# A change to a kernel

A Trainium2 kernel in raw Bass. Each change is traced through the code before it is run; then its result is given, and at the end why.

## The kernel

This version passes the check below. Parts that the changes do not touch are left out, as marked.

~~~python
import concourse.bass as bass
from concourse import mybir
from contextlib import ExitStack
def fsmn_ternary_layer(nc, x_in, W1_in, b1_in, W2_in, b2_in, mw_in, w_in, alpha_in, bias_in,
                       ident_in, tapsum_in, out):
    f32 = mybir.dt.float32
    f32r = mybir.dt.float32r
    ALU = mybir.AluOpType
    ACT = mybir.ActivationFunctionType
    AX = mybir.AxisListType
    B, S, D = x_in.shape
    TAPS = mw_in.shape[0] - 1
    P = 128
    KH = D // P
    TILES = B * S // P
    CH = 4
    N = CH * P
    CHUNKS = TILES // CH
    CPB = CHUNKS // B
    L = 32
    Q = P // L
    NB = S // L
    LAGS = (TAPS + L - 2) // L + 1
    LEAD = LAGS - 1
    G = KH * L
    GS = 4
    SLOTS = 4
    USES = G // GS // SLOTS
    RUN = LAGS * L
    WROW = P
    assert L - 1 + RUN <= WROW
    C_TAPS, C_TAIL, C_SUM, C_MW0, C_B1, C_ALL = 0, TAPS, 2 * TAPS, 2 * TAPS + 1, 2 * TAPS + 2, 2 * TAPS + 3
    EPS = 1e-5
    WARM = 16
    FIRST = 3
    THRESH = 0.7 / (D * D)
    x_dram = x_in.rearrange("b (t p) c -> p (b t) c", p=P)
    out_dram = out.rearrange("b (t p) c -> p (b t) c", p=P)
    taps_dram = nc.dram_tensor("padded_taps", [Q, G, WROW], f32, kind="Internal")
    ctx = ExitStack()
    with ctx:
        def sb(name, shape, dt=f32):
            return ctx.enter_context(nc.sbuf_tensor(name, shape, dt))
        def sem(name):
            return ctx.enter_context(nc.semaphore(name))
        x = sb("x", [P, TILES, D])
        p = sb("p", [P, G, B, LEAD + NB])
        runs = sb("runs", [P, G, RUN])
        T = [sb(f"T{s}", [P, GS, LAGS, Q, L]) for s in range(SLOTS)]
        y = sb("y", [P, G, B * NB])
        yT0 = p[:, 0:L, :, :].rearrange("p g b n -> p (g b n)")[:, 0:B * S]
        yT1 = [sb(f"yT1_{j}", [P, N]) for j in range(2)]
        xn = [sb(f"xn{j}", [P, CH, D]) for j in range(2)]
        hi = [[sb(f"hi{j}{h}", [P, N], f32r) for h in range(KH)] for j in range(2)]
        lo = [[sb(f"lo{j}{h}", [P, N], f32r) for h in range(KH)] for j in range(2)]
        ffn = [sb(f"ffn{u}", [P, 2 * D]) for u in range(2)]
        stats = [sb(f"stats{j}", [P, CH, 6]) for j in range(2)]
        meanvar = [sb(f"meanvar{j}", [P, CH, 2]) for j in range(2)]
# ... lines 59 to 66 left out
        ones = sb("ones", [P, P])
        tapsum = sb("tapsum", [TAPS + 2, C_ALL])
        mw = sb("mw", [TAPS + 2, D])
        W1 = sb("W1", [P, KH, D])
        W2 = sb("W2", [P, KH, D])
        W1h, W1l = sb("W1h", [P, KH, D], f32r), sb("W1l", [P, KH, D], f32r)
        W2h, W2l = sb("W2h", [P, KH, D], f32r), sb("W2l", [P, KH, D], f32r)
        w, tern = (ffn[u][:, :].rearrange("p (h d) -> p h d", h=KH) for u in range(2))
        wneg = yT1[0][:, :].rearrange("p (h d) -> p h d", h=KH)
        wabs = sb("wabs", [P, 1])
        warm = sb("warm", [P, 1])
        wT = sb("wT", [P, KH, D], f32r)
        delta = sb("delta", [P, 2])
        alpha = sb("alpha", [P, 1])
        biases = sb("biases", [P, 2, D])
        taps = sb("taps", [P, KH, C_ALL])
        wpad = sb("wpad", [P, KH, WROW])
        xsums = sb("xsums", [P, KH, CHUNKS])
        xsum = sb("xsum", [P, KH, B])
# ... lines 86 to 88 left out
        constT = sb("constT", [P, KH, B, P])
        tail = sb("tail", [P, KH, TAPS])
        biasrow = sb("biasrow", [P, D])
        rows = sb("rows", [P, B, D])
        edge = sb("edge", [TAPS, D])
        def bank(name):
            return ctx.enter_context(nc.psum_tensor(name, [P, N], f32))
        xT_ps = [bank(f"xT_ps{h}") for h in range(KH)]
        pT_ps = [bank(f"pT_ps{h}") for h in range(KH)]
        o_ps = [bank(f"o_ps{u}") for u in range(2)]
        y_ps = [bank(f"y_ps{u}") for u in range(2)]
# ... lines 100 to 105 left out
        zeroed = sem("zeroed")
# ... lines 107 to 110 left out
        runs_loaded = sem("runs_loaded")
        T_built = [sem(f"T_built{s}") for s in range(SLOTS)]
        stats_done, agg_done, var_done, std_done = sem("stats_done"), sem("agg_done"), sem("var_done"), sem("std_done")
        rinv_done, newt_done, newt2_done, rstd_done = sem("rinv_done"), sem("newt_done"), sem("newt2_done"), sem("rstd_done")
# ... lines 115 to 119 left out
        pT_mm = [sem(f"pT_mm{h}") for h in range(KH)]
        p_done = [sem(f"p_done{h}") for h in range(KH)]
        o_mm = [sem(f"o_mm{u}") for u in range(2)]
        o_taken = [sem(f"o_taken{u}") for u in range(2)]
        ffn_added = [sem(f"ffn_added{u}") for u in range(2)]
        xsum_done, total_mm, const_a, const_done = sem("xsum_done"), sem("total_mm"), sem("const_a"), sem("const_done")
        constT_done, tail_done, rows_mm, edge_mm = sem("constT_done"), sem("tail_done"), sem("rows_mm"), sem("edge_mm")
        biasrow_done, rows_done, edge_done, rows_added, edge_added = (
            sem("biasrow_done"), sem("rows_done"), sem("edge_done"), sem("rows_added"), sem("edge_added"))
        y_mm = [sem(f"y_mm{u}") for u in range(2)]
        y_done = [sem(f"y_done{u}") for u in range(2)]
        first_half_used = sem("first_half_used")
        yT0_done, yT1_done = sem("yT0_done"), sem("yT1_done")
        yhi_done = [sem(f"yhi_done{h}") for h in range(KH)]
        ylo_done = [sem(f"ylo_done{h}") for h in range(KH)]
        out_done = [sem(f"out_done{u}") for u in range(2)]
        out_stored = sem("out_stored")
        ds = bass.ds
        chunk_tiles = lambda k, first=0, count=CH: ds(k * CH + first, count)
        turn = lambda k: k + 2
        block = ctx.enter_context(nc.Block())
        def build_T(engine, s, q, use):
            rows_q = slice(q * L, (q + 1) * L)
            engine.tensor_copy(T[s][rows_q, :, :, q, :],
                               runs[rows_q, ds(use * (SLOTS * GS) + s * GS, GS), :].rearrange("p g (l j) -> p g l j", j=L)
                               ).then_inc(T_built[s], 1)
        @block.sync
        def _(sp):
            def load_x(k):
                sp.dma_start(x[:, k * CH:(k + 1) * CH, :], x_dram[:, k * CH:(k + 1) * CH, :]).then_inc(x_loaded[k], 16)
            for u in range(2):
                sp.dma_start(x[:, 2 * u:2 * u + 2, :], x_dram[:, 2 * u:2 * u + 2, :]).then_inc(x0_loaded[u], 16)
            sp.dma_start(W1[:, :, :], W1_in.rearrange("(h p) c -> p h c", p=P)).then_inc(W1_loaded, 16)
            sp.dma_start(ident[:, :], ident_in).then_inc(ident_loaded, 16)
            load_x(1)
            sp.dma_start(w, w_in.rearrange("(h p) d -> p h d", p=P)).then_inc(w_loaded, 16)
            sp.dma_start(mw[0:TAPS + 1, :], mw_in).then_inc(mw_loaded, 16)
            sp.dma_start(mw[TAPS + 1:TAPS + 2, :], b1_in.rearrange("(a c) -> a c", a=1)).then_inc(mw_loaded, 16)
            sp.dma_start(tapsum[:, :], tapsum_in).then_inc(mw_loaded, 16)
            load_x(2)
            sp.dma_start(alpha[:, :], alpha_in.partition_broadcast(P)).then_inc(small_loaded, 16)
            sp.dma_start(biases[:, 0, :], b2_in.partition_broadcast(P)).then_inc(small_loaded, 16)
            sp.dma_start(biases[:, 1, :], bias_in.partition_broadcast(P)).then_inc(small_loaded, 16)
            for k in range(3, CHUNKS // 2):
                load_x(k)
            sp.wait_ge(wpad_done, 1)
            for q in range(Q):
                sp.dma_start(taps_dram[q, :, :].rearrange("(h r) x -> r h x", h=KH),
                             wpad[q * L:(q + 1) * L, :, :]).then_inc(taps_stored, 16)
            for k in range(CHUNKS // 2, CHUNKS):
                load_x(k)
            sp.wait_ge(taps_stored, 16 * Q)
            for q in range(Q):
                sp.dma_start(runs[q * L:(q + 1) * L, :, :],
                             bass.AP(tensor=taps_dram, offset=q * G * WROW, ap=[[1, L], [WROW, G], [1, RUN]])
                             ).then_inc(runs_loaded, 16)
            sp.dma_start(W2[:, :, :], W2_in.rearrange("(h p) c -> p h c", p=P)).then_inc(W2_loaded, 16)
            def store(k, u):
                sp.wait_ge(out_done[u], k + 1)
                sp.dma_start(out_dram[:, chunk_tiles(k, 2 * u, 2), :], x[:, chunk_tiles(k, 2 * u, 2), :]
                             ).then_inc(out_stored, 16)
            with sp.Fori(0, CHUNKS - 1) as k:
                for u in range(2):
                    store(k, u)
            store(CHUNKS - 1, 0)
            for t in range(2):
                sp.wait_ge(out_done[1], CHUNKS + t)
                sp.dma_start(out_dram[:, TILES - 2 + t, :], x[:, TILES - 2 + t, :]).then_inc(out_stored, 16)
            sp.wait_ge(out_stored, 16 * (2 * CHUNKS + 1))
        @block.gpsimd
        def _(pool):
            nc.gpsimd.memset(ones[:, :], 1.0).then_inc(zeroed, 1)
            nc.gpsimd.memset(wpad[:, :, :], 0.0).then_inc(zeroed, 1)
            nc.gpsimd.memset(p[:, :, :, 0:LEAD], 0.0).then_inc(zeroed, 1)
            for s in range(SLOTS):
                if s == SLOTS - 1:
                    pool.wait_ge(W1h_done, 1)
                    nc.gpsimd.tensor_tensor(W1l[:, :, :], W1[:, :, :], W1h[:, :, :].bitcast(f32),
                                            ALU.subtract).then_inc(W1l_done, 1)
                nc.gpsimd.memset(T[s][:, :, :, :, :], 0.0).then_inc(zeroed, 1)
            pool.wait_ge(delta_done, 2)
            nc.gpsimd.tensor_scalar(wneg, w, delta[:, 1:2], None, ALU.is_lt).then_inc(wneg_done, 1)
            pool.wait_ge(zeroed, 2)
            pool.wait_ge(taps_done, 1)
            nc.gpsimd.tensor_copy(wpad[:, :, L - 1:L - 1 + TAPS], taps[:, :, 0:TAPS]).then_inc(wpad_done, 1)
            pool.wait_ge(small_loaded, 16 * 3)
            nc.gpsimd.tensor_tensor(biasrow[:, :], biases[:, 0, :], biases[:, 1, :], ALU.add).then_inc(biasrow_done, 1)
            def add_ffn(k):
                for u in range(2):
                    pool.wait_ge(o_taken[u], k + 1)
                    at = x[:, chunk_tiles(k, 2 * u, 2), :]
                    nc.gpsimd.tensor_tensor(at, at, ffn[u][:, :].rearrange("p (t c) -> p t c", t=2),
                                            ALU.add).then_inc(ffn_added[u], 1)
            with pool.Fori(0, CHUNKS - 1) as k:
                add_ffn(k)
            pool.wait_ge(rows_done, 1)
            for b in range(B):
                with pool.Fori(0, 2 * CPB) as k:
                    at = x[:, ds(k * 2 + b * (2 * 2 * CPB), 2), :]
                    pool.wait_ge(ffn_added[1], CHUNKS - 1)
                    nc.gpsimd.tensor_tensor(at, at, rows[:, b:b + 1, :].to_broadcast([P, 2, D]),
                                            ALU.add).then_inc(rows_added, 1)
            pool.wait_ge(edge_done, 1)
            pool.wait_ge(rows_added, 2 * CHUNKS)
            for b in range(B):
                at = x[0:TAPS, b * CPB * CH, :]
                if b:
                    pool.wait_ge(edge_added, b)
                nc.gpsimd.tensor_tensor(at, at, edge[:, :], ALU.add).then_inc(edge_added, 1)
            add_ffn(CHUNKS - 1)
            def y_low(k, j):
                pool.wait_ge(yhi_done[0], k + 1)
                nc.gpsimd.tensor_tensor(lo[j][0][:, :], yT0[:, ds(k * N, N)], hi[j][0][:, :].bitcast(f32),
                                        ALU.subtract).then_inc(ylo_done[0], 1)
            with pool.Fori(0, CHUNKS // 2) as i:
                for j in range(2):
                    y_low(2 * i + j, j)
        @block.scalar
        def _(act):
            def root(n, j, tiles=slice(0, CH)):
                act.wait_ge(var_done, n)
                nc.scalar.activation(std[j][:, tiles], var[j][:, tiles], ACT.Sqrt).then_inc(std_done, 1)
            def normalise_tile(k, j, t):
                return nc.scalar.activation(xn[j][:, t, :], x[:, k * CH + t, :], ACT.Identity,
                                            bias=shift[j][:, t:t + 1], scale=rstd[j][:, t:t + 1])
            def normalise(k, j, reused):
                act.wait_ge(shift_done, turn(k))
                if reused:
                    act.wait_ge(xT_mm[KH - 1], k - 1)
                for t in range(CH):
                    last = normalise_tile(k, j, t)
                last.then_inc(xn_done, 1)
            def x_high(k, j, reused):
                for h in range(KH):
                    act.wait_ge(xT_mm[h], k + 1)
                    if reused and h == 0:
                        act.wait_ge(o_mm[1], k - 1)
                    nc.scalar.activation(hi[j][h][:, :], xT_ps[h][:, :], ACT.Copy,
                                         accum_out=xsums[:, h, ds(k, 1)]).then_inc(hi_done[h], 1)
            def take_ffn(k):
                for u in range(2):
                    act.wait_ge(o_mm[u], k + 1)
                    act.wait_ge(ffn_added[u], k)
                    nc.scalar.activation(ffn[u][:, :], o_ps[u][:, :], ACT.Copy,
                                         scale=alpha[:, 0:1]).then_inc(o_taken[u], 1)
            act.wait_ge(zeroed, 1)
            nc.scalar.activation(warm[:, :], ones[:, 0:1], ACT.Sqrt)
            root(1, 0, slice(0, 2))
            act.wait_ge(W1_loaded, 16)
            nc.scalar.activation(W1h[:, :, :], W1[:, :, :], ACT.Copy).then_inc(W1h_done, 1)
            root(2, 0, slice(2, CH))
            def normalise_first(k, j):
                act.wait_ge(shift_done, turn(k) if k else 1)
                if k >= 2:
                    act.wait_ge(xT_mm[KH - 1], k - 1)
                for t in range(2):
                    normalise_tile(k, j, t).then_inc(xn_first[0], 1)
            normalise_first(0, 0)
            act.wait_ge(w_loaded, 16)
            nc.scalar.activation(wneg, w, ACT.Abs, accum_out=wabs[:, 0:1]).then_inc(wabs_done, 1)
            x_high(0, 0, False)
            root(turn(1), 1)
            normalise_first(1, 1)
            x_high(1, 1, False)
            act.wait_ge(wT_mm, 1)
            nc.scalar.activation(wT[:, :, :], y_ps[1][:, :].rearrange("p (h o) -> p h o", h=KH),
                                 ACT.Copy).then_inc(wT_done, 1)
            root(turn(2), 0)
            normalise_first(2, 0)
            act.wait_ge(small_loaded, 16 * 3)
            take_ffn(0)
            def first_phase(k, j, more=2):
                if more >= 2:
                    root(turn(k + 2), j)
                if more >= 1:
                    x_high(k + 1, 1 - j, True)
                if more >= 2:
                    normalise(k + 2, j, True)
                take_ffn(k)
            first_phase(1, 1)
            with act.Fori(1, CHUNKS // 2 - 1) as i:
                for j in range(2):
                    first_phase(2 * i + j, j)
            first_phase(CHUNKS - 2, 0, more=1)
            act.wait_ge(W2_loaded, 16)
            nc.scalar.activation(W2h[:, :, :], W2[:, :, :], ACT.Copy).then_inc(W2h_done, 1)
            def take_y(i, s):
                act.wait_ge(y_mm[s % 2], i * (SLOTS // 2) + s // 2 + 1)
                nc.scalar.activation(y[:, ds(i * (SLOTS * GS) + s * GS, GS), :],
                                     y_ps[s % 2][:, :].rearrange("p (g n) -> p g n", g=GS),
                                     ACT.Copy).then_inc(y_done[s % 2], 1)
            def y_high_first(k, j):
                act.wait_ge(yT0_done, k + 1)
                nc.scalar.activation(hi[j][0][:, :], yT0[:, ds(k * N, N)], ACT.Copy).then_inc(yhi_done[0], 1)
            def y_high_second(k, j):
                act.wait_ge(yT1_done, k + 1)
                nc.scalar.activation(hi[j][1][:, :], yT1[j][:, :], ACT.Copy).then_inc(yhi_done[1], 1)
            with act.Fori(0, USES - 1) as i:
                for s in range(SLOTS):
                    take_y(i, s)
            take_ffn(CHUNKS - 1)
            for s in range(SLOTS):
                if s == 2:
                    for j in range(2):
                        act.wait_ge(o_mm[1], j + CHUNKS - 1)
                        y_high_first(j, j)
                take_y(USES - 1, s)
            for j in range(2):
                y_high_second(j, j)
            with act.Fori(1, CHUNKS // 2) as i:
                for j in range(2):
                    k = 2 * i + j
                    act.wait_ge(first_half_used, k - 1)
                    y_high_first(k, j)
                    act.wait_ge(o_mm[1], k + CHUNKS - 1)
                    y_high_second(k, j)
        @block.vector
        def _(dve):
            V = nc.vector
            def tile_statistics(k, j, tiles):
                for t in tiles:
                    V.bn_stats(stats[j][:, t, :], x[:, k * CH + t, :]).then_inc(stats_done, 1)
            def aggregate(k, j, tiles):
                dve.wait_ge(stats_done, k * CH + tiles[-1] + 1)
                for t in tiles:
                    last = V.bn_aggr(meanvar[j][:, t, :], stats[j][:, t, :])
                last.then_inc(agg_done, 1)
            def variance(n, j, tiles=slice(0, CH)):
                dve.wait_ge(agg_done, n)
                V.tensor_scalar(var[j][:, tiles], meanvar[j][:, tiles, 1], EPS, None, ALU.add).then_inc(var_done, 1)
            def statistics(k, j):
                dve.wait_ge(x_loaded[k], 16)
                tile_statistics(k, j, range(CH))
                aggregate(k, j, range(CH))
                variance(turn(k), j)
            def invert(n, j, tiles=slice(0, CH)):
                dve.wait_ge(std_done, n)
                V.reciprocal(rinv[j][:, tiles], std[j][:, tiles]).then_inc(rinv_done, 1)
            def newton_a(n, j, tiles=slice(0, CH)):
                dve.wait_ge(rinv_done, n)
                V.scalar_tensor_tensor(newt[j][:, tiles], rinv[j][:, tiles], -0.5, rinv[j][:, tiles],
                                       ALU.mult, ALU.mult).then_inc(newt_done, 1)
            def newton_b(n, j, tiles=slice(0, CH)):
                dve.wait_ge(newt_done, n)
                V.tensor_tensor(newt2[j][:, tiles], newt[j][:, tiles], var[j][:, tiles], ALU.mult).then_inc(newt2_done, 1)
            def newton_c(n, j, tiles=slice(0, CH)):
                dve.wait_ge(newt2_done, n)
                V.scalar_tensor_tensor(rstd[j][:, tiles], newt2[j][:, tiles], 1.5, rinv[j][:, tiles],
                                       ALU.add, ALU.mult).then_inc(rstd_done, 1)
            def shifts(n, j, tiles=slice(0, CH)):
                dve.wait_ge(rstd_done, n)
                V.scalar_tensor_tensor(shift[j][:, tiles], meanvar[j][:, tiles, 0], -1.0, rstd[j][:, tiles],
                                       ALU.mult, ALU.mult).then_inc(shift_done, 1)
            def x_low(k, j, h):
                dve.wait_ge(hi_done[h], k + 1)
                V.tensor_tensor(lo[j][h][:, :], xT_ps[h][:, :], hi[j][h][:, :].bitcast(f32),
                                ALU.subtract).then_inc(lo_done[h], 1)
            def to_filter_layout(k, h):
                dve.wait_ge(pT_mm[h], k + 1)
                dst = p[:, h * L:(h + 1) * L, ds(k // CPB, 1), ds((k % CPB) * (N // L) + LEAD, N // L)]
                V.transpose(dst.rearrange("p r b n -> p (b n) r"),
                            pT_ps[h][:, :].rearrange("p (n i) -> p n i", i=L)[:, :, ::-1]).then_inc(p_done[h], 1)
            def normalise_rest(k, j):
                dve.wait_ge(shift_done, turn(k))
                if k >= 2:
                    dve.wait_ge(xT_mm[KH - 1], k - 1)
                for t in range(2, CH):
                    V.tensor_scalar(xn[j][:, t, :], x[:, k * CH + t, :], rstd[j][:, t:t + 1], shift[j][:, t:t + 1],
                                    ALU.mult, ALU.add).then_inc(xn_first[1], 1)
            a, b = slice(0, 2), slice(2, CH)
            dve.wait_ge(x0_loaded[0], 16)
# ... lines 391 to 408 left out
            def invert_fully(k, j):
                invert(turn(k), j)
                newton_a(turn(k), j)
                newton_b(turn(k), j)
                newton_c(turn(k), j)
                shifts(turn(k), j)
            statistics(1, 1)
            dve.wait_ge(wsum_mm, 1)
            V.tensor_scalar(delta[:, 0:1], y_ps[1][:, 0:1], THRESH, None, ALU.mult).then_inc(delta_done, 1)
            V.tensor_scalar(delta[:, 1:2], y_ps[1][:, 0:1], -THRESH, None, ALU.mult).then_inc(delta_done, 1)
            x_low(0, 0, 0)
            x_low(0, 0, 1)
            invert_fully(1, 1)
            normalise_rest(1, 1)
            dve.wait_ge(taps_mm, 1)
            V.tensor_copy(taps[:, :, :], y_ps[0][:, 0:KH * C_ALL].rearrange("p (h c) -> p h c", h=KH)).then_inc(taps_done, 1)
            dve.wait_ge(wneg_done, 1)
            V.scalar_tensor_tensor(tern, w, delta[:, 0:1], wneg, ALU.is_gt, ALU.subtract).then_inc(tern_done, 1)
            to_filter_layout(0, 0)
            dve.wait_ge(x_loaded[2], 16)
# ... lines 429 to 437 left out
            def first_phase(k, j, more=2):
                if more >= 2:
                    statistics(k + 2, j)
                to_filter_layout(k, 0)
                if more >= 2:
                    invert(turn(k + 2), j)
                to_filter_layout(k, 1)
                if more >= 2:
                    newton_a(turn(k + 2), j)
                    newton_b(turn(k + 2), j)
                    newton_c(turn(k + 2), j)
                    shifts(turn(k + 2), j)
                if more >= 1:
                    x_low(k + 1, 1 - j, 0)
                    x_low(k + 1, 1 - j, 1)
            for k in range(1, CHUNKS - 2):
                first_phase(k, k % 2)
            dve.wait_ge(runs_loaded, 16 * Q)
            dve.wait_ge(zeroed, 3 + SLOTS)
            def build_slot(s, i):
                for q in range(Q):
                    build_T(V, s, q, i)
            build_slot(0, 0)
            first_phase(CHUNKS - 2, 0, more=1)
            build_slot(1, 0)
            V.tensor_reduce(xsum[:, :, :], xsums[:, :, :].rearrange("p h (b k) -> p h b k", b=B),
                            axis=AX.X, op=ALU.add).then_inc(xsum_done, 1)
            first_phase(CHUNKS - 1, 1, more=0)
            V.tensor_tensor(b1sum[:, :], taps[:, :, C_B1], taps[:, :, C_SUM], ALU.mult).then_inc(const_a, 1)
            for h in range(KH):
                last = V.tensor_scalar(tail[:, h, :], taps[:, h, C_TAIL:C_TAIL + TAPS], taps[:, h, C_B1:C_B1 + 1], None, ALU.mult)
            last.then_inc(tail_done, 1)
            dve.wait_ge(total_mm, 1)
            for h in range(KH):
                V.scalar_tensor_tensor(total[:, h, :], taps[:, h, C_B1:C_B1 + 1].to_broadcast([P, B]), float(S),
                                       xT_ps[0][:, B * h:B * h + B], ALU.mult, ALU.add).then_inc(const_a, 1)
            dve.wait_ge(const_a, 1 + KH)
            for h in range(KH):
                V.tensor_scalar(const[:, h, :], total[:, h, :], taps[:, h, C_MW0:C_MW0 + 1], b1sum[:, h:h + 1],
                                ALU.mult, ALU.add).then_inc(const_done, 1)
            dve.wait_ge(const_done, KH)
            V.tensor_copy(constT[:, :, :, :], const[:, :, :].unsqueeze(3).to_broadcast([P, KH, B, P])).then_inc(constT_done, 1)
            dve.wait_ge(rows_mm, 1)
            dve.wait_ge(biasrow_done, 1)
            for b in range(B):
                last = V.tensor_tensor(rows[:, b, :], xT_ps[1][:, b * D:(b + 1) * D], biasrow[:, :], ALU.add)
            last.then_inc(rows_done, 1)
            dve.wait_ge(edge_mm, 1)
            V.tensor_copy(edge[:, :], pT_ps[0][0:TAPS, 0:D]).then_inc(edge_done, 1)
            def from_filter_layout(dst, k, h):
                src = y[:, h * L:(h + 1) * L, ds(k * (N // L), N // L)].rearrange("p r n -> p n r")
                return V.transpose(dst.rearrange("p (n i) -> p n i", i=L), src)
            for s in range(2, SLOTS):
                build_slot(s, 0)
            def rebuild_slot(i, s):
                dve.wait_ge(y_mm[s % 2], (i - 1) * (SLOTS // 2) + s // 2 + 1)
                build_slot(s, i)
            assert USES // KH + 1 == USES - 1
            with dve.Fori(1, USES - 1) as i:
                for s in range(SLOTS):
                    rebuild_slot(i, s)
            dve.wait_ge(W2h_done, 1)
            V.tensor_tensor(W2l[:, :, :], W2[:, :, :], W2h[:, :, :].bitcast(f32), ALU.subtract).then_inc(W2l_done, 1)
            for u in range(2):
                dve.wait_ge(y_done[u], G // GS // KH // 2)
            for s in range(SLOTS):
                rebuild_slot(USES - 1, s)
                for k in range(s * CHUNKS // SLOTS, (s + 1) * CHUNKS // SLOTS):
                    from_filter_layout(yT0[:, ds(k * N, N)], k, 0).then_inc(yT0_done, 1)
            for u in range(2):
                dve.wait_ge(y_done[u], G // GS // 2)
            def y_transposed(k, j):
                if k >= 2:
                    dve.wait_ge(ylo_done[1], k - 1)
                from_filter_layout(yT1[j][:, :], k, 1).then_inc(yT1_done, 1)
            def y_low(k, j):
                dve.wait_ge(yhi_done[1], k + 1)
                V.tensor_tensor(lo[j][1][:, :], yT1[j][:, :], hi[j][1][:, :].bitcast(f32),
                                ALU.subtract).then_inc(ylo_done[1], 1)
            def finish(k, u):
                dve.wait_ge(o_mm[u], k + CHUNKS + 1)
                at = x[:, chunk_tiles(k, 2 * u, 2), :]
                V.tensor_tensor(at, out_ps[k % 2][u][:, :].rearrange("p (t c) -> p t c", t=2), at,
                                ALU.add).then_inc(out_done[u], 1)
            for k in range(2):
                y_transposed(k, k)
                y_low(k, k)
            y_transposed(2, 0)
            dve.wait_ge(rows_added, 2 * CHUNKS)
            dve.wait_ge(edge_added, B)
            for k in range(CHUNKS - 1):
                finish(k, 0)
                if k + 3 < CHUNKS:
                    y_transposed(k + 3, (k + 3) % 2)
                finish(k, 1)
                if k + 2 < CHUNKS:
                    y_low(k + 2, k % 2)
            for u in range(2):
                dve.wait_ge(ffn_added[u], CHUNKS)
            finish(CHUNKS - 1, 0)
            for t in range(2):
                dve.wait_ge(o_mm[1], 2 * CHUNKS + t)
                at = x[:, TILES - 2 + t, :]
                V.tensor_tensor(at, last_ps[:, :] if t else out_ps[(CHUNKS - 1) % 2][1][:, 0:D], at,
                                ALU.add).then_inc(out_done[1], 1)
        @block.tensor
        def _(pe):
            mm = nc.tensor.matmul
            def transposes(k, j):
                pe.wait_ge(xn_done, k - FIRST + 1)
                for h in range(KH):
                    pe.wait_ge(lo_done[h], k)
                    for t in range(CH):
                        last = nc.tensor.transpose(xT_ps[h][:, t * P:(t + 1) * P], xn[j][:, t, h * P:(h + 1) * P], ident[:, :])
                    last.then_inc(xT_mm[h], 1)
            def project(k, j, halves=range(KH)):
                for h in halves:
                    pe.wait_ge(p_done[h], k)
                    hs = slice(h * P, (h + 1) * P)
                    for d in range(KH):
                        if h == 0:
                            pe.wait_ge(hi_done[d], k + 1)
                        mm(pT_ps[h][:, :], W1h[:, d, hs], hi[j][d][:, :], start=(d == 0), stop=False)
                        mm(pT_ps[h][:, :], W1l[:, d, hs], hi[j][d][:, :], start=False, stop=False)
                    for d in range(KH):
                        if h == 0:
                            pe.wait_ge(lo_done[d], k + 1)
                        last = mm(pT_ps[h][:, :], W1h[:, d, hs], lo[j][d][:, :], start=False, stop=(d == KH - 1))
                    last.then_inc(pT_mm[h], 1)
            def feed_forward(k, j, pairs=range(2)):
                for u in pairs:
                    pe.wait_ge(o_taken[u], k)
                    for t in range(2):
                        cols = slice((2 * u + t) * P, (2 * u + t + 1) * P)
                        for d in range(KH):
                            mm(o_ps[u][:, t * D:(t + 1) * D], hi[j][d][:, cols], wT[:, d, :], start=(d == 0), stop=False)
                            last = mm(o_ps[u][:, t * D:(t + 1) * D], lo[j][d][:, cols], wT[:, d, :],
                                      start=False, stop=(d == KH - 1))
                    last.then_inc(o_mm[u], 1)
            pe.wait_ge(zeroed, 1)
            for _ in range(WARM):
                mm(y_ps[1][:, 0:P], ones[:, :], ones[:, :], start=True, stop=True)
            pe.wait_ge(ident_loaded, 16)
            def first_transposes(k, j):
                for t in (0, 2, 1, 3):
                    pe.wait_ge(xn_first[t // 2], 2 * k + t % 2 + 1)
                    for h in range(KH):
                        if t == 0 and k > 0:
                            pe.wait_ge(lo_done[h], k)
                        last = nc.tensor.transpose(xT_ps[h][:, t * P:(t + 1) * P], xn[j][:, t, h * P:(h + 1) * P], ident[:, :])
                        if t == CH - 1:
                            last.then_inc(xT_mm[h], 1)
# ... lines 590 to 598 left out
            def first_phase(k, j):
                project(k, j)
                transposes(k + 1, 1 - j)
                feed_forward(k, j)
# ... lines 603 to 628 left out
            def filter_slot(i, s):
                pe.wait_ge(T_built[s], Q * (i + 1))
                pe.wait_ge(y_done[s % 2], i * (SLOTS // 2) + s // 2)
                for g in range(GS):
                    for lag in range(LAGS):
                        moving = p[:, ds(i * (SLOTS * GS) + s * GS + g, 1), :, LEAD - lag:LEAD - lag + NB]
                        last = mm(y_ps[s % 2][:, g * B * NB:(g + 1) * B * NB], T[s][:, g, lag, :, :].rearrange("p q j -> p (q j)"),
                                  moving.rearrange("p g b n -> p (g b) n"), start=(lag == 0), stop=(lag == LAGS - 1))
                last.then_inc(y_mm[s % 2], 1)
            pe.wait_ge(taps_done, 1)
            for h in range(KH):
                pe.wait_ge(p_done[h], CHUNKS)
            pe.wait_ge(zeroed, 3 + SLOTS)
            filter_slot(0, 0)
            pe.wait_ge(W2_loaded, 16)
            pe.wait_ge(constT_done, 1)
            pe.wait_ge(tail_done, 1)
            for b in range(B):
                for h in range(KH):
                    last = mm(xT_ps[1][:, b * D:(b + 1) * D], constT[:, h, b, :], W2[:, h, :], start=(h == 0), stop=(h == KH - 1))
            last.then_inc(rows_mm, 1)
            for h in range(KH):
                last = mm(pT_ps[0][0:TAPS, 0:D], tail[:, h, :], W2[:, h, :], start=(h == 0), stop=(h == KH - 1))
            last.then_inc(edge_mm, 1)
            for s in range(1, SLOTS):
                filter_slot(0, s)
            with pe.Fori(1, USES - 1) as i:
                for s in range(SLOTS):
                    filter_slot(i, s)
            feed_forward(CHUNKS - 1, 1)
            for s in range(SLOTS):
                filter_slot(USES - 1, s)
            pe.wait_ge(W2l_done, 1)
            pe.wait_ge(rows_done, 1)
            def output_half(k, j, h, reused=True, final=False):
                pe.wait_ge(yhi_done[h], k + 1)
                pe.wait_ge(ylo_done[h], k + 1)
                for u in range(2):
                    if h == 0 and reused:
                        pe.wait_ge(out_done[u], k - 1)
                    for t in range(2):
                        cols = slice((2 * u + t) * P, (2 * u + t + 1) * P)
                        alone = final and u == 1 and t == 1
                        dst = last_ps[:, :] if alone else out_ps[j][u][:, t * D:(t + 1) * D]
                        mm(dst, hi[j][h][:, cols], W2h[:, h, :], start=(h == 0 and (t == 0 or alone)), stop=False,
                           skip_group_check=True)
                        mm(dst, hi[j][h][:, cols], W2l[:, h, :], start=False, stop=False, skip_group_check=True)
# ... lines 676 to 696 left out
_INS = ["L0_attn_input_data", "L0_attn_W1", "L0_attn_bias1", "L0_attn_W2", "L0_attn_bias2",
        "L0_attn_memory_weights", "L0_ffn_weight", "L0_ffn_alpha", "L0_ffn_bias"]
def _constants(taps):
    import numpy as np
    m = np.zeros((taps + 2, 2 * taps + 3), np.float32)
# ... lines 702 to 711 left out
def kernel(**inputs):
# ... lines 713 to 718 left out
    for name, a in [(n, inputs[n]) for n in _INS] + list(consts.items()):
        a = np.ascontiguousarray(a)
        arrays[f"in_{name}_dram"] = a
        args.append(nc.dram_tensor(f"in_{name}_dram", a.shape, mybir.dt.from_np(a.dtype), kind="ExternalInput").ap())
    shape = inputs["L0_attn_input_data"].shape
    args.append(nc.dram_tensor("out_dram", shape, mybir.dt.float32, kind="ExternalOutput").ap())
# ... lines 725 to 728 left out
~~~

## The check

Each version is built for the chip and then run in the instruction-level simulator with its race detector on. The run must end, and the outputs must be finite and agree with the reference within bounds. A version can fail by a data race, a semaphore race, a deadlock, NaN or inf, wrong values, a read of memory that it has not written, or a refusal by the build. The simulator fills memory that was never written with NaN and refuses most reads of bytes that still belong to an earlier tile. The race detector takes semaphore waits and drains, with what follows from them, as order. Queue order serves between TensorE's matmuls and transposes, except in the row-tile case below; on another engine it does not order a compute instruction's write after an earlier compute instruction's read, whatever the distance. It also counts as data races, when nothing orders them, two engines on one PSUM bank and 32-partition quadrant, reads included; two matmuls from different row tiles of one tiling mode into one bank and quadrant; and two Pool instructions in which different Q7 cores both read or both write the same 16 partitions, the cores being counted from each operand's start partition. A wait on an engine's compute instruction covers its earlier compute instructions. Most reads of SBUF or PSUM bytes last written under another tensor's name are refused, padding included.

## Change 1, to the kernel above

~~~diff
--- before.py
+++ after.py
@@ -20,15 +20,17 @@
     L = 32
     Q = P // L
     NB = S // L
-    LAGS = (TAPS + L - 2) // L + 1
+    LAGS = 2
+    LATE = TAPS - 1 - L
     LEAD = LAGS - 1
     G = KH * L
     GS = 4
+    DVE_Q = 3
     SLOTS = 4
     USES = G // GS // SLOTS
     RUN = LAGS * L
-    WROW = P
-    assert L - 1 + RUN <= WROW
+    WROW = RUN + L
+    assert 0 <= LATE < L
     C_TAPS, C_TAIL, C_SUM, C_MW0, C_B1, C_ALL = 0, TAPS, 2 * TAPS, 2 * TAPS + 1, 2 * TAPS + 2, 2 * TAPS + 3
     EPS = 1e-5
     WARM = 16
@@ -47,9 +49,10 @@
         p = sb("p", [P, G, B, LEAD + NB])
         runs = sb("runs", [P, G, RUN])
         T = [sb(f"T{s}", [P, GS, LAGS, Q, L]) for s in range(SLOTS)]
+        ends = sb("ends", [P, KH, B * NB, LATE])
+        late = sb("late", [P, KH, B * NB, LATE])
         y = sb("y", [P, G, B * NB])
-        yT0 = p[:, 0:L, :, :].rearrange("p g b n -> p (g b n)")[:, 0:B * S]
-        yT1 = [sb(f"yT1_{j}", [P, N]) for j in range(2)]
+        yT = [p[:, h * L:(h + 1) * L, :, :].rearrange("p g b n -> p (g b n)")[:, 0:B * S] for h in range(KH)]
         xn = [sb(f"xn{j}", [P, CH, D]) for j in range(2)]
         hi = [[sb(f"hi{j}{h}", [P, N], f32r) for h in range(KH)] for j in range(2)]
         lo = [[sb(f"lo{j}{h}", [P, N], f32r) for h in range(KH)] for j in range(2)]
@@ -72,7 +75,7 @@
         W1h, W1l = sb("W1h", [P, KH, D], f32r), sb("W1l", [P, KH, D], f32r)
         W2h, W2l = sb("W2h", [P, KH, D], f32r), sb("W2l", [P, KH, D], f32r)
         w, tern = (ffn[u][:, :].rearrange("p (h d) -> p h d", h=KH) for u in range(2))
-        wneg = yT1[0][:, :].rearrange("p (h d) -> p h d", h=KH)
+        wneg = y[:, 0:KH * D // (B * NB), :].rearrange("p (h e) n -> p h (e n)", h=KH)
         wabs = sb("wabs", [P, 1])
         warm = sb("warm", [P, 1])
         wT = sb("wT", [P, KH, D], f32r)
@@ -129,7 +132,10 @@
         y_mm = [sem(f"y_mm{u}") for u in range(2)]
         y_done = [sem(f"y_done{u}") for u in range(2)]
         first_half_used = sem("first_half_used")
-        yT0_done, yT1_done = sem("yT0_done"), sem("yT1_done")
+        ends_done = [sem(f"ends_done{h}") for h in range(KH)]
+        late_done = sem("late_done")
+        turned = [sem(f"turned{h}") for h in range(KH)]
+        yT_done = [sem(f"yT_done{h}") for h in range(KH)]
         yhi_done = [sem(f"yhi_done{h}") for h in range(KH)]
         ylo_done = [sem(f"ylo_done{h}") for h in range(KH)]
         out_done = [sem(f"out_done{u}") for u in range(2)]
@@ -138,11 +144,14 @@
         chunk_tiles = lambda k, first=0, count=CH: ds(k * CH + first, count)
         turn = lambda k: k + 2
         block = ctx.enter_context(nc.Block())
-        def build_T(engine, s, q, use):
+        def build_T(copy, s, q, use):
             rows_q = slice(q * L, (q + 1) * L)
-            engine.tensor_copy(T[s][rows_q, :, :, q, :],
-                               runs[rows_q, ds(use * (SLOTS * GS) + s * GS, GS), :].rearrange("p g (l j) -> p g l j", j=L)
-                               ).then_inc(T_built[s], 1)
+            copy(T[s][rows_q, :, :, q, :],
+                 runs[rows_q, ds(use * (SLOTS * GS) + s * GS, GS), :].rearrange("p g (l j) -> p g l j", j=L)
+                 ).then_inc(T_built[s], 1)
+        def add_late(engine, h, k):
+            first = yT[h][:, ds(k * N, N)].rearrange("p (n i) -> p n i", i=L)[:, :, 0:LATE]
+            engine.tensor_tensor(first, first, late[:, h, ds(k * (N // L), N // L), :], ALU.add).then_inc(yT_done[h], 1)
         @block.sync
         def _(sp):
             def load_x(k):
@@ -191,6 +200,7 @@
             nc.gpsimd.memset(ones[:, :], 1.0).then_inc(zeroed, 1)
             nc.gpsimd.memset(wpad[:, :, :], 0.0).then_inc(zeroed, 1)
             nc.gpsimd.memset(p[:, :, :, 0:LEAD], 0.0).then_inc(zeroed, 1)
+            nc.gpsimd.memset(late[:, :, :, :], 0.0).then_inc(zeroed, 1)
             for s in range(SLOTS):
                 if s == SLOTS - 1:
                     pool.wait_ge(W1h_done, 1)
@@ -229,10 +239,15 @@
             add_ffn(CHUNKS - 1)
             def y_low(k, j):
                 pool.wait_ge(yhi_done[0], k + 1)
-                nc.gpsimd.tensor_tensor(lo[j][0][:, :], yT0[:, ds(k * N, N)], hi[j][0][:, :].bitcast(f32),
+                nc.gpsimd.tensor_tensor(lo[j][0][:, :], yT[0][:, ds(k * N, N)], hi[j][0][:, :].bitcast(f32),
                                         ALU.subtract).then_inc(ylo_done[0], 1)
-            with pool.Fori(0, CHUNKS // 2) as i:
+            for j in range(2):
+                y_low(j, j)
+            pool.wait_ge(yT_done[1], 2)
+            with pool.Fori(1, CHUNKS // 2) as i:
                 for j in range(2):
+                    pool.wait_ge(turned[1], 2 * i + j + 1)
+                    add_late(nc.gpsimd, 1, 2 * i + j)
                     y_low(2 * i + j, j)
         @block.scalar
         def _(act):
@@ -262,6 +277,12 @@
                     act.wait_ge(ffn_added[u], k)
                     nc.scalar.activation(ffn[u][:, :], o_ps[u][:, :], ACT.Copy,
                                          scale=alpha[:, 0:1]).then_inc(o_taken[u], 1)
+            def take_ends(k):
+                for h in range(KH):
+                    act.wait_ge(p_done[h], k + 1)
+                    nc.scalar.activation(ends[:, h, ds(k * (N // L), N // L), :],
+                                         pT_ps[h][:, :].rearrange("p (n i) -> p n i", i=L)[:, :, L - LATE:L],
+                                         ACT.Copy).then_inc(ends_done[h], 1)
             act.wait_ge(zeroed, 1)
             nc.scalar.activation(warm[:, :], ones[:, 0:1], ACT.Sqrt)
             root(1, 0, slice(0, 2))
@@ -286,6 +307,7 @@
                                  ACT.Copy).then_inc(wT_done, 1)
             root(turn(2), 0)
             normalise_first(2, 0)
+            take_ends(0)
             act.wait_ge(small_loaded, 16 * 3)
             take_ffn(0)
             def first_phase(k, j, more=2):
@@ -295,12 +317,14 @@
                     x_high(k + 1, 1 - j, True)
                 if more >= 2:
                     normalise(k + 2, j, True)
+                take_ends(k)
                 take_ffn(k)
             first_phase(1, 1)
             with act.Fori(1, CHUNKS // 2 - 1) as i:
                 for j in range(2):
                     first_phase(2 * i + j, j)
             first_phase(CHUNKS - 2, 0, more=1)
+            take_ends(CHUNKS - 1)
             act.wait_ge(W2_loaded, 16)
             nc.scalar.activation(W2h[:, :, :], W2[:, :, :], ACT.Copy).then_inc(W2h_done, 1)
             def take_y(i, s):
@@ -309,14 +333,22 @@
                                      y_ps[s % 2][:, :].rearrange("p (g n) -> p g n", g=GS),
                                      ACT.Copy).then_inc(y_done[s % 2], 1)
             def y_high_first(k, j):
-                act.wait_ge(yT0_done, k + 1)
-                nc.scalar.activation(hi[j][0][:, :], yT0[:, ds(k * N, N)], ACT.Copy).then_inc(yhi_done[0], 1)
+                act.wait_ge(yT_done[0], k + 1)
+                nc.scalar.activation(hi[j][0][:, :], yT[0][:, ds(k * N, N)], ACT.Copy).then_inc(yhi_done[0], 1)
             def y_high_second(k, j):
-                act.wait_ge(yT1_done, k + 1)
-                nc.scalar.activation(hi[j][1][:, :], yT1[j][:, :], ACT.Copy).then_inc(yhi_done[1], 1)
+                act.wait_ge(yT_done[1], k + 1)
+                nc.scalar.activation(hi[j][1][:, :], yT[1][:, ds(k * N, N)], ACT.Copy).then_inc(yhi_done[1], 1)
+            def build(i, s):
+                if i is not None:
+                    act.wait_ge(y_mm[s % 2], (i - 1) * (SLOTS // 2) + s // 2 + 1)
+                for q in range(DVE_Q, Q):
+                    build_T(nc.scalar.copy, s, q, 0 if i is None else i)
+            for s in range(2, SLOTS):
+                build(None, s)
             with act.Fori(0, USES - 1) as i:
                 for s in range(SLOTS):
                     take_y(i, s)
+                    build(i + 1, s)
             take_ffn(CHUNKS - 1)
             for s in range(SLOTS):
                 if s == 2:
@@ -453,10 +485,10 @@
             for k in range(1, CHUNKS - 2):
                 first_phase(k, k % 2)
             dve.wait_ge(runs_loaded, 16 * Q)
-            dve.wait_ge(zeroed, 3 + SLOTS)
+            dve.wait_ge(zeroed, 4 + SLOTS)
             def build_slot(s, i):
-                for q in range(Q):
-                    build_T(V, s, q, i)
+                for q in range(DVE_Q if i or s >= 2 else Q):
+                    build_T(V.tensor_copy, s, q, i)
             build_slot(0, 0)
             first_phase(CHUNKS - 2, 0, more=1)
             build_slot(1, 0)
@@ -484,51 +516,74 @@
             last.then_inc(rows_done, 1)
             dve.wait_ge(edge_mm, 1)
             V.tensor_copy(edge[:, :], pT_ps[0][0:TAPS, 0:D]).then_inc(edge_done, 1)
-            def from_filter_layout(dst, k, h):
+            def add_late_tap(h, m):
+                tap = taps[:, h, L + 1 + m:L + 2 + m]
+                src = ends[:, h, 0:B * NB - 2, LATE - 1 - m:LATE]
+                dst = late[:, h, 2:B * NB, 0:m + 1]
+                if m == LATE - 1:
+                    dve.wait_ge(ends_done[h], CHUNKS)
+                    V.tensor_scalar(dst, src, tap, None, ALU.mult).then_inc(late_done, 1)
+                else:
+                    dve.wait_ge(late_done, h * LATE + LATE - 1 - m)
+                    V.scalar_tensor_tensor(dst, src, tap, dst, ALU.mult, ALU.add).then_inc(late_done, 1)
+            def from_filter_layout(h, k):
                 src = y[:, h * L:(h + 1) * L, ds(k * (N // L), N // L)].rearrange("p r n -> p n r")
-                return V.transpose(dst.rearrange("p (n i) -> p n i", i=L), src)
-            for s in range(2, SLOTS):
-                build_slot(s, 0)
+                V.transpose(yT[h][:, ds(k * N, N)].rearrange("p (n i) -> p n i", i=L), src).then_inc(turned[h], 1)
+            def add_late_here(h, k):
+                dve.wait_ge(turned[h], k + 1)
+                add_late(V, h, k)
             def rebuild_slot(i, s):
                 dve.wait_ge(y_mm[s % 2], (i - 1) * (SLOTS // 2) + s // 2 + 1)
                 build_slot(s, i)
-            assert USES // KH + 1 == USES - 1
-            with dve.Fori(1, USES - 1) as i:
+            for s in range(2, SLOTS):
+                build_slot(s, 0)
+            late_taps = [(h, m) for h in range(KH) for m in reversed(range(LATE))]
+            for i in range(1, USES - 1):
                 for s in range(SLOTS):
                     rebuild_slot(i, s)
+                    for h, m in late_taps[:2]:
+                        add_late_tap(h, m)
+                    late_taps = late_taps[2:]
             dve.wait_ge(W2h_done, 1)
             V.tensor_tensor(W2l[:, :, :], W2[:, :, :], W2h[:, :, :].bitcast(f32), ALU.subtract).then_inc(W2l_done, 1)
             for u in range(2):
                 dve.wait_ge(y_done[u], G // GS // KH // 2)
+            dve.wait_ge(late_done, KH * LATE)
+            for b in range(1, B):
+                V.memset(late[:, :, b * NB:b * NB + 2, :], 0.0).then_inc(late_done, 1)
+            dve.wait_ge(late_done, KH * LATE + B - 1)
             for s in range(SLOTS):
                 rebuild_slot(USES - 1, s)
-                for k in range(s * CHUNKS // SLOTS, (s + 1) * CHUNKS // SLOTS):
-                    from_filter_layout(yT0[:, ds(k * N, N)], k, 0).then_inc(yT0_done, 1)
+                chunks = range(s * CHUNKS // SLOTS, (s + 1) * CHUNKS // SLOTS)
+                for k in chunks:
+                    from_filter_layout(0, k)
+                for k in chunks:
+                    add_late_here(0, k)
             for u in range(2):
                 dve.wait_ge(y_done[u], G // GS // 2)
-            def y_transposed(k, j):
-                if k >= 2:
-                    dve.wait_ge(ylo_done[1], k - 1)
-                from_filter_layout(yT1[j][:, :], k, 1).then_inc(yT1_done, 1)
             def y_low(k, j):
                 dve.wait_ge(yhi_done[1], k + 1)
-                V.tensor_tensor(lo[j][1][:, :], yT1[j][:, :], hi[j][1][:, :].bitcast(f32),
+                V.tensor_tensor(lo[j][1][:, :], yT[1][:, ds(k * N, N)], hi[j][1][:, :].bitcast(f32),
                                 ALU.subtract).then_inc(ylo_done[1], 1)
             def finish(k, u):
                 dve.wait_ge(o_mm[u], k + CHUNKS + 1)
                 at = x[:, chunk_tiles(k, 2 * u, 2), :]
                 V.tensor_tensor(at, out_ps[k % 2][u][:, :].rearrange("p (t c) -> p t c", t=2), at,
                                 ALU.add).then_inc(out_done[u], 1)
-            for k in range(2):
-                y_transposed(k, k)
-                y_low(k, k)
-            y_transposed(2, 0)
+            from_filter_layout(1, 0)
+            add_late_here(1, 0)
+            from_filter_layout(1, 1)
+            add_late_here(1, 1)
+            y_low(0, 0)
+            from_filter_layout(1, 2)
+            y_low(1, 1)
+            from_filter_layout(1, 3)
             dve.wait_ge(rows_added, 2 * CHUNKS)
             dve.wait_ge(edge_added, B)
             for k in range(CHUNKS - 1):
                 finish(k, 0)
-                if k + 3 < CHUNKS:
-                    y_transposed(k + 3, (k + 3) % 2)
+                if k + 4 < CHUNKS:
+                    from_filter_layout(1, k + 4)
                 finish(k, 1)
                 if k + 2 < CHUNKS:
                     y_low(k + 2, k % 2)
@@ -552,7 +607,7 @@
                     last.then_inc(xT_mm[h], 1)
             def project(k, j, halves=range(KH)):
                 for h in halves:
-                    pe.wait_ge(p_done[h], k)
+                    pe.wait_ge(ends_done[h], k)
                     hs = slice(h * P, (h + 1) * P)
                     for d in range(KH):
                         if h == 0:
@@ -638,7 +693,7 @@
             pe.wait_ge(taps_done, 1)
             for h in range(KH):
                 pe.wait_ge(p_done[h], CHUNKS)
-            pe.wait_ge(zeroed, 3 + SLOTS)
+            pe.wait_ge(zeroed, 4 + SLOTS)
             filter_slot(0, 0)
             pe.wait_ge(W2_loaded, 16)
             pe.wait_ge(constT_done, 1)
~~~

### Trace

1. Hunks in order.
- Constants: LAGS becomes 2, LATE = TAPS-1-L, LEAD becomes 1, DVE_Q = 3, WROW = RUN+L.
- SBUF: `ends` and `late` [P, KH, B*NB, LATE] are new, `yT1` goes, and `yT[h]` are two views of `p`. `wneg` moves into `y`.
- Semaphores: ends_done[h], late_done, turned[h], yT_done[h].
- Helpers: `build_T` takes a copy function; `add_late` is new.
- Pool: memset of `late`, and an add of late parts for half 1.
- ACT: `take_ends` reads pT_ps; `build` writes quarter 3 of T.
- DVE: late taps, three quarters of T, new order of transposes.
- PE: `project` waits on ends_done instead of p_done; the zeroed count is 4+SLOTS.

2. Sizes. A bank N = 512 holds 2*D, so D = 256 and KH = 2. It also holds GS*B*NB, so B*NB = 128, B*S = 4096, CHUNKS = 8, G = 64 and USES = 4. The old assert on WROW allows LAGS up to 3. `late_taps` is drained two at a time over i = 1, 2 and four slots, so 16 entries; LATE = 8 (TAPS = 41) fits exactly. TAPS itself comes from an input whose shape is not printed.

3. Is the arithmetic right? T at lag 0 and 1 covers delays up to 32+i at position i. Missing delays are 33+m with m >= i, from position 64+i-33-m = 31+i-m two blocks earlier. In `ends`, which starts at position 32-LATE, that is index LATE-1-m+i, i = 0..m, matching `LATE - 1 - m:LATE` and `0:m + 1`. The tap column L+1+m is delay 33+m. Blocks shift by two, and the blocks b*NB and b*NB+1 are zeroed again for b >= 1; blocks 0 and 1 keep Pool's zeros. The values agree.

4. Does the shorter tap row still hold everything? Runs read up to 31+63 = 94, below WROW = 96. The copy into `wpad[:, :, L - 1:L - 1 + TAPS]` ends at 72 for TAPS = 41, and at most 95 under the assert. The slices LEAD-lag are 1 and 0, inside 1+NB. Both fit.

5. `yT[h]`: each half of `p` has 32*(B+128) elements per partition, at least 4096. Could yT[1] overwrite p that a filter still reads? `from_filter_layout(1, 0)` follows `dve.wait_ge(y_done[u], G // GS // 2)`, which is 8 per u, all sixteen filter slots. Half 0 waits for 4 per u, which is i = 0 and 1, groups 0..31. Ordered.

6. `wneg` is y[:, 0:4, :], 512 elements, viewed [P, 2, 256]. Its last reader, `tern`, is on DVE before `to_filter_layout(0, 0)`. The first `take_y` needs y_mm[0], and PE's filter first waits p_done = 8 from DVE, so y is overwritten only afterwards.

7. zeroed: ones 1, wpad 2, p 3, late 4, T 5..8. The waits at 4+SLOTS = 8 cover all of them, and lower waits still name the first two.

8. ACT builds T quarter 3 with no printed wait on runs_loaded or on zeroed 8. Are these bytes ready? `build(None, 2)` comes after `take_ends(7)`, which waits p_done[h] >= 8. That increment comes from DVE's `first_phase(CHUNKS - 1, 1, more=0)`, issued after `dve.wait_ge(runs_loaded, 16 * Q)` and the zeroed wait. The chain carries the order. Operands are 32 partitions from 96, SBUF to SBUF, fp32, legal on ScalarE.

9. T_built counts. Slots 0 and 1 at use 0: DVE gives 4. Slots 2 and 3: DVE 3, ACT 1. Uses 1..3: DVE 3 after y_mm, ACT 1 in `build(i + 1, s)` after the same y_mm value. PE waits 4*(i+1), and no increment of the next use can precede PE's own y_mm. Every wait needs exactly all outstanding increments.

10. First-phase loop. PE `project(k)` waits ends_done[h] >= k, set by `take_ends(k-1)` on ACT, behind `normalise(k+1)`. That needs shifts(k+1), which DVE issues after to_filter_layout(k-1, 1), whose own wait is on project(k-1). For k = 1, `take_ends(0)` needs p_done 1; the start of the PE and DVE sequences is left out. No cycle is visible for k = 2, a middle k, or 7.

11. pT_ps readers. ACT reads bank pT_ps[h] after p_done[h] >= k+1, so after DVE's transpose; the next write of that bank by `project(k+1)` waits ends_done[h] >= k+1. For k = 0..6 the ACT read is fenced. For k = 7 there is no project(8). Who writes pT_ps next? `mm(pT_ps[0][0:TAPS, 0:D], tail[:, h, :], W2[:, h, :], ...)`, the edge matmul.

12. What orders that write after `take_ends(7)`? PE before it waits: taps_done, `pe.wait_ge(p_done[h], CHUNKS)` (DVE), zeroed, T_built[0] >= 4 (all four from DVE for slot 0), y_done[0] >= 0 (already true), W2_loaded (DMA), constT_done and tail_done (DVE). The DVE instructions behind those waits depend on xsums through hi_done 8 from `x_high(7)`, which ACT issues in `first_phase(CHUNKS - 2, 0, more=1)`, before take_ends(6), take_ffn(6) and take_ends(7).

13. Could a later ACT increment cover it? After take_ends(7) ACT raises W2h_done, T_built[2] and [3], y_done. DVE's printed wait on W2h_done stands after edge_done; PE waits T_built[2] in `filter_slot(0, s)` after the edge matmuls. DVE's `dve.wait_ge(ends_done[h], CHUNKS)` is in add_late_tap, also after the edge copy. So no printed line makes PE wait for ends_done[0] = 8. The unseen PE lines before `filter_slot` are untouched by the change and cannot name ends_done.

14. Overlap: ACT reads pT_ps[0] on all 128 partitions, columns 24..31 of each 32 for LATE = 8. The edge matmul writes partitions 0..40, columns 0..255. The same words are touched, besides one bank and quadrants 0 and 1. The Trainium skill, page PSUM, says two engines on one bank and quadrant are not arbitrated and must be guarded by semaphore. After ACT sees p_done[0] = 8 nothing bounds how late its read runs; filter_slot(0, 0) only makes overlap unlikely in time. DVE's edge copy of pT_ps[0] is unordered with the ACT read too.

15. Remaining places. DVE late taps chain through late_done 1, 2, ... and reach 16 for LATE = 8. The memset waits 16. Pool's add for k = 2..7 waits turned[1] >= k+1, and yT_done[1] goes 1, 2 from DVE, then Pool after `pool.wait_ge(yT_done[1], 2)`. DVE transposes four chunks ahead, so y_low(k+2) finds its chunk. SBUF shrinks: `ends` and `late` add 16 KiB, T, runs and yT1 free about 20 KiB.

16. Forecast: the first fault met should be a data race on pT_ps[0] between ACT's last `take_ends` read and PE's edge matmul, since the moved fence on ends_done stops at 7. A deadlock in the late taps would need LATE above 8, which nothing printed suggests. Only an unusual wait in unseen lines would save the version.

Verdict before the run: it fails with a data race (chance of passing: 9 in 100).

### Result

The version failed with a data race.

~~~text
PsumBankConflict: PSUM bank conflict (core 0): PE WRITE(pT_ps0) and the earlier Activation READ(pT_ps0) both use PSUM bank 2, partitions 0-31, and nothing orders them: the earlier instruction is Activation instruction #84 and engine PE is only synchronized with Activation instructions through #81.
Prior Instruction I-550 : ACT Activation wait:S[p_done0]>=8 out=[dt.float32@ends_set+784:[[1792, 128], [1, 112]]] in=[dt.float32@pT_ps0_set+25:[[512, 128], [32, 16], [1, 7]], 0, 1, 0] func=ActivationFunctionType.Copy  update:S[ends_done0]++1
Current Instruction I-1566 :  PE Matmult out=[dt.float32@pT_ps0_set:[[512, 40], [1, 256]]] in=[dt.float32@W2_set:[[512, 128], [1, 256]], dt.float32@tail_set:[[80, 128], [1, 40]]] start_tensor_calc=True stop_tensor_calc=False tile_size=(128, 64) tile_position=(0, 0) 
~~~

## Trying a fix

Steps 11 to 14 found this race: I-550 is `take_ends(7)`, raising `ends_done[0]` to 8; I-1566 is the edge matmul. The 7-column read and 40-row write give LATE = 7 and TAPS = 40. PE must wait for that eighth increment before writing `pT_ps[0]`.

~~~diff
--- before.py
+++ after.py
@@ -703,4 +703,5 @@
                     last = mm(xT_ps[1][:, b * D:(b + 1) * D], constT[:, h, b, :], W2[:, h, :], start=(h == 0), stop=(h == KH - 1))
             last.then_inc(rows_mm, 1)
+            pe.wait_ge(ends_done[0], CHUNKS)
             for h in range(KH):
                 last = mm(pT_ps[0][0:TAPS, 0:D], tail[:, h, :], W2[:, h, :], start=(h == 0), stop=(h == KH - 1))
~~~

The wait puts ACT's last read of bank `pT_ps[0]` before the edge matmul, and DVE's edge copy follows through `edge_mm`. It should not deadlock: `take_ends(CHUNKS - 1)` needs earlier projections and feed-forwards only, chunk 6's likely in left-out PE lines. Nothing printed writes `pT_ps[1]` before PE waits on later ACT work. With LATE = 7 the late chain reaches 14, as its wait expects. The remaining risk is a fault in the late-tap or output tail that this race hid. Chance of passing: 87 in 100.

The patched version passed the check.

The pass confirms that one wait removes the reported race and that no other fault shows in the simulator; the patched version was not run on a chip. The patch cures the fault and keeps the whole change. It gives up the overlap of the edge matmul with ScalarE's last copy from `pT_ps[0]`, which was the race itself; the last copy from `pT_ps[1]` reads another bank and is not held. The same wait could stand earlier, beside `pe.wait_ge(p_done[h], CHUNKS)`, which would also hold `filter_slot(0, 0)`. The deadlock argument rests partly on a guess at left-out PE lines. Its "only" is also too narrow: `take_ends(CHUNKS - 1)` further needs PE's transposes for chunk 7 and, through `p_done`, VectorE's waits on `runs_loaded` and `zeroed`; none of these waits for the edge matmul.

## Why change 1 failed

The deciding rule is in the check and in the Trainium skill's PSUM page: two engines on one bank and quadrant must be ordered by semaphore. Before the change VectorE's transpose was the last reader of chunk 7, and PE's wait on `p_done[h]` at `CHUNKS` covered it. The page says the hardware does not arbitrate, so a chip that overlaps the two would report a collision and may read wrong data.

The trace in hindsight. Steps 11 to 14 decided it, reaching the reported pair by the reported cause. Step 2's "LATE = 8 (TAPS = 41) fits exactly" holds as arithmetic, but the run has TAPS = 40 and LATE = 7, with 14 late taps in 16 places. Hence step 4's `wpad` end is 71, step 14's columns are 25 to 31 and its partitions 0 to 39, and in step 15 the "reach 16 for LATE = 8" and "The memset waits 16" become 14. Its 16 KiB for `ends` and `late` becomes 14 KiB. No verdict turned on these. Steps 10, 12 and 13 rested partly on left-out lines; the message settles the ordering doubt, and the pass of the patched version settles the remaining places for the simulator.

To carry over. When a change gives a PSUM bank a second reading engine and moves the writer's wait to that reader, check the read of the last chunk against the next access of that bank by another engine outside the loop.
